# A change to a kernel

A Trainium2 kernel in raw Bass. Each change is traced through the code before it is run; then its result is given, and at the end why.

## The inputs

From the reference program:

~~~python
kernel_name = 'mk_flamingo_gated_d1_seqx_r4_717db2'
~~~

The reference program's inputs, by name, type and shape:

~~~text
x: float32 [4, 1024, 256]
ctx_1024: float32 [4, 64, 256]
g_xattn: float32 [1]
g_ffn: float32 [1]
L0_xattn_w_qs: float32 [16, 256, 64]
L0_xattn_w_ks: float32 [16, 256, 64]
L0_xattn_w_vs: float32 [16, 256, 64]
L0_xattn_w_proj: float32 [256, 1024]
L0_xattn_b_proj: float32 [256]
L0_ffn_gate_w: float32 [8, 256]
L0_ffn_w1: float32 [8, 256, 1024]
L0_ffn_w2: float32 [8, 1024, 256]
~~~

## The kernel

This version passes the check below. Parts that the changes do not touch are left out, as marked.

~~~python
from contextlib import ExitStack
import numpy as np
import concourse.bass as bass
from concourse import mybir
F32 = mybir.dt.float32
F16 = mybir.dt.float16
U32 = mybir.dt.uint32
I32 = mybir.dt.int32
ACT = mybir.ActivationFunctionType
ALU = mybir.AluOpType
AX = mybir.AxisListType
P = 128
B, L, D = 4, 1024, 256
M, H, DK = 64, 16, 64
E, F = 8, 1024
T = B * L
KD = D // P
NP = H // 2
TG = 4
G = TG * P
NG = T // G
GB = L // G
NS = NG * NP
FC = F // P
EPS = 1e-5
WS = 64.0
PS = 64.0
REGION = T + P
ROW = D + 2
NB = (2 * T + E * (P - 1)) // P
HELD = 1
BIG = 3.0e38
WN = 2 * KD * F
LAST = 6
WC = 8
def after(eng, sem, count):
    if isinstance(count, int) and count <= 0:
        return
    eng.wait_ge(sem, count)
def build(nc, x, ctxt, g_xattn, g_ffn, wq, wk, wv, wproj, bproj, gate, w1, w2, out):
    dram = dict(
        x=x, ctxt=ctxt, g_xattn=g_xattn, g_ffn=g_ffn, wq=wq, wk=wk, wv=wv, wproj=wproj, bproj=bproj, gate=gate, w1=w1, w2=w2,
        out=out,
        records=nc.dram_tensor("records", (E * REGION + P, ROW), F32, kind="Internal").ap(),
        w_split=nc.dram_tensor("w_split", (E, P, 2, WN), F16, kind="Internal").ap(),
    )
    with ExitStack() as keep:
        def sb(name, shape, dt):
            return keep.enter_context(nc.sbuf_tensor(name, shape, dt))
        ident = sb("ident", [P, P], F32)
        table = sb("table", [1, 2 * NB], I32)
        loads_base = sb("loads_base", [1, 8], F32)
        weights = nc.alloc_sbuf_tensor_at("weights", [P, E, 2, WN], F16, offset=nc.sbuf_base)
        sb("weights_held", [P, HELD, 2, WN], F16)
        with ExitStack() as stage_ctx:
            attention(nc, stage_ctx, dram, ident, table, weights)
        with ExitStack() as stage_ctx:
            experts(nc, stage_ctx, dram, ident, table, loads_base, weights)
def attention(nc, ctx, dram, ident, table, weights):
    x_groups = dram["x"].rearrange("b l d -> (b l) d").rearrange("(g p t) d -> g p t d", p=P, t=TG)
    out_groups = dram["out"][0:T, :].rearrange("(g p t) d -> g p t d", p=P, t=TG)
    records, w_split = dram["records"], dram["w_split"]
    def sb(name, shape, dt):
        return ctx.enter_context(nc.sbuf_tensor(name, shape, dt))
    def psum(name, shape):
        return ctx.enter_context(nc.psum_tensor(name, shape, F32))
    def sem(name):
        return ctx.enter_context(nc.semaphore(name))
    wq_h, wq_l = (sb(f"wq_{s}", [P, KD, H * DK], F16) for s in "hl")
    wp_h, wp_l = (sb(f"wp_{s}", [P, NP, D], F16) for s in "hl")
    kb_h, kb_l = (sb(f"kb_{s}", [P, B, NP, 2 * M], F16) for s in "hl")
    vb_h, vb_l = (sb(f"vb_{s}", [P, B, NP, 2, DK], F16) for s in "hl")
    gate_t = sb("gate_t", [P, KD, E], F32)
    bias_rows = sb("bias_rows", [1, 2, D], F16)
    ones = sb("ones", [P, P], F16)
    before = sb("before", [P, P], F16)
    iota_e = sb("iota_e", [P, TG, E], F32)
    e_off = sb("e_off", [P, TG, E], F32)
    tok_ids = sb("tok_ids", [P, TG], F32)
    minus_half = sb("minus_half", [P, TG], F32)
    pad_rec = sb("pad_rec", [P, ROW], F32)
    tanhs = sb("tanhs", [P, 2], F32)
    gains = sb("gains", [P, 2], F32)
    seen = sb("seen", [P, E], F32)
    seen_h = sb("seen_h", [P, E], F16)
    stage = sb("stage", [P, WN], F32)
    split = sb("split", [P, 2, WN], F16)
    ctx_sb = sb("ctx_sb", [P, 2, D], F32)
    gate_sb = sb("gate_sb", [E, D], F32)
    bias_sb = sb("bias_sb", [1, D], F32)
    xin = sb("xin", [P, 2, TG, D], F32)
    xres = sb("xres", [P, 2, TG, D], F32)
    stats = sb("stats", [P, 2, TG, 6], F32)
    mv = sb("mv", [P, 2, TG, 2], F32)
    vare = sb("vare", [P, 2, TG], F32)
    rstd = sb("rstd", [P, 2, TG], F32)
    shift = sb("shift", [P, 2, TG], F32)
    xn = sb("xn", [P, TG, D], F32)
    xt_h, xt_l = (sb(f"xt_{s}", [P, 2, KD, G], F16) for s in "hl")
    q32 = sb("q32", [P, NP, G], F32)
    q_h, q_l = (sb(f"q_{s}", [P, 2, G], F16) for s in "hl")
    smax = sb("smax", [P, 2, TG, 2], F32)
    ssub = sb("ssub", [P, 2, TG, 2, M], F32)
    ex = sb("ex", [P, 2, TG, 2 * M], F32)
    e_h, e_l = (sb(f"e_{s}", [P, 2, G], F16) for s in "hl")
    esum, rinv = (sb(n, [P, 2, TG, 2], F32) for n in ("esum", "rinv"))
    pn = sb("pn", [P, 2, TG, 2 * M], F32)
    r32 = sb("r32", [P, 2, G], F32)
    r_h, r_l = (sb(f"r_{s}", [P, 2, G], F16) for s in "hl")
    rec = sb("rec", [P, 2, 2, TG, ROW], F32)
    x2t = sb("x2t", [P, KD, G], F32)
    lg, lg2, cand, pos = (sb(n, [P, TG, E], F32) for n in ("lg", "lg2", "cand", "pos"))
    mask = sb("mask", [P, 2, TG, E], F32)
    mboth = sb("mboth", [P, TG, E], F16)
    mtiles = sb("mtiles", [P, E], F32)
    top = sb("top", [P, 2, TG], F32)
    choice = sb("choice", [P, 2, TG], F32)
    delta, edelta, wsum, wfirst = (sb(n, [P, TG], F32) for n in ("delta", "edelta", "wsum", "wfirst"))
    slot = sb("slot", [P, 2, 2, TG], U32)
    spare_slot = sb("spare_slot", [P, 1], U32)
    pad_first = sb("pad_first", [1, E], I32)
    wait_mark = sb("wait_mark", [P, 2], F32)
    steps_128 = sb("steps_128", [1, E, T // P], F32)
    under = sb("under", [1, E, T // P], F32)
    upto = sb("upto", [1, E, E], F32)
    cum = sb("cum", [1, E, E], F32)
    block_no = sb("block_no", [1, NB, E], F32)
    past = sb("past", [1, NB, E], F32)
    count1, blocks, ends = (sb(n, [1, E], F32) for n in ("count1", "blocks", "ends"))
    blk_e, blk_s = (sb(n, [1, NB], F32) for n in ("blk_e", "blk_s"))
    wq_sb = q32[:, 0:4, :].rearrange("p a g -> p (a g)")
    wp_sb = q32[:, 4:8, :].rearrange("p a g -> p (a g)").rearrange("p (c n) -> p c n", c=KD)
    ctx_t = x2t[:, :, :].rearrange("p k (b c m) -> p k b c m", b=B, c=2)
    wk_sb, wv_sb = (split[:, i, :].bitcast(F32) for i in range(2))
    wk_cols = rec[:, 0].rearrange("p c t w -> p (c t w)")[:, 0:KD * H * DK].rearrange("p (k n) -> p k n", k=KD)
    q_ps = [psum(f"q_ps{i}", [P, G]) for i in range(2)]
    s_ps = psum("s_ps", [P, TG, 2, M])
    pt_ps = psum("pt_ps", [P, G])
    ot_ps = psum("ot_ps", [P, G])
    pj_ps = psum("pj_ps", [P, TG, D])
    job_ps = psum("job_ps", [P, G])
    gain_in, gate_in, bias_in, ctx_in, wk_in, wv_in, wq_in, wp_in = (sem(n) for n in (
        "gain_in", "gate_in", "bias_in", "ctx_in", "wk_in", "wv_in", "wq_in", "wp_in"))
    stage_in = [sem(f"stage_in{i}") for i in range(2)]
    split_stored = [sem(f"split_stored{i}") for i in range(2)]
    x_in = [sem(f"x_in{i}") for i in range(2)]
    xres_in = [sem(f"xres_in{i}") for i in range(2)]
    records_in = [sem(f"records_in{i}") for i in range(2)]
    pads_in, x1_stored = sem("pads_in"), sem("x1_stored")
    base_set, consts_set, k_zeroed, v_zeroed, wk_laid, setup_ops, tanh_done = (sem(n) for n in (
        "base_set", "consts_set", "k_zeroed", "v_zeroed", "wk_laid", "setup_ops", "tanh_done"))
    ctx_tp, ctx_copied, gate_tp, gate_copied, wp_tp, wp_hi, wp_lo, wq_hi, wq_lo, bias_hi = (sem(n) for n in (
        "ctx_tp", "ctx_copied", "gate_tp", "gate_copied", "wp_tp", "wp_hi", "wp_lo", "wq_hi", "wq_lo", "bias_hi"))
    k_mm, k_hi, k_lo, v_mm, v_hi, v_lo = (sem(n) for n in ("k_mm", "k_hi", "k_lo", "v_mm", "v_hi", "v_lo"))
    ln1_ops, ln1_rstd, ln1_shift, xn_done, xt_tp, xt_hi, xt_lo = (sem(n) for n in ("ln1_ops", "ln1_rstd", "ln1_shift", "xn_done", "xt_tp", "xt_hi", "xt_lo"))
    q_mm, q_sb, q_hi, q_lo, s_mm, s_max, s_sub, e_x, pt_mm, e_hi, e_lo = (sem(n) for n in (
        "q_mm", "q_sb", "q_hi", "q_lo", "s_mm", "s_max", "s_sub", "e_x", "pt_mm", "e_hi", "e_lo"))
    e_sum, e_inv, p_nrm, ot_mm, r_mul, r_hi, r_lo, pj_mm = (sem(n) for n in (
        "e_sum", "e_inv", "p_nrm", "ot_mm", "r_mul", "r_hi", "r_lo", "pj_mm"))
    x1_done, ln2_ops, ln2_rstd, ln2_shift, ln2_done, rec_done, x2_tp, x2_copied = (sem(n) for n in (
        "x1_done", "ln2_ops", "ln2_rstd", "ln2_shift", "ln2_done", "rec_done", "x2_tp", "x2_copied"))
    lg_mm, lg_read, top_done, ed_done, m_done, pos_mm, pos_read, slots_done, route_ops = (sem(n) for n in (
        "lg_mm", "lg_read", "top_done", "ed_done", "m_done", "pos_mm", "pos_read", "slots_done", "route_ops"))
    split_hi, split_lo, pad_slots, table_ops = (sem(n) for n in ("split_hi", "split_lo", "pad_slots", "table_ops"))
    CONSTS = 12
    ROUTE = 17
    def pair_no(g, p):
        return g * NP + p
    def known(g, least):
        return not isinstance(g, int) or g >= least
    def has_next(g):
        return not isinstance(g, int) or g < NG - 1
    def at(ap, i, pattern, **sizes):
        return ap[i] if isinstance(i, int) else ap[bass.ds(i, 1)].rearrange(pattern, **sizes)
    def pieces(g, p):
        if isinstance(g, int) and g == 0:
            return range(2 * (p - 4), 2 * (p - 4) + 2) if p >= 4 else ()
        return (p,)
    def d_chunk(a, k):
        return a.rearrange("p (n k) -> p k n", k=KD)[:, k]
    def rows_by_head(w):
        return w.rearrange("h (p k) j -> p h (k j)", k=KD)
    def by_head(w_sb):
        return w_sb.rearrange("p (h n) -> p h n", h=H)
    def w_chunk(w_sb, k, first, n):
        return w_sb.rearrange("p (h k j) -> p k h j", h=H, k=KD)[:, k, first:first + n, :]
    def heads_of(wq, k, half):
        return wq[:, k, half * H * DK // 2:(half + 1) * H * DK // 2].rearrange("p (h j) -> p h j", j=DK)
    block = ctx.enter_context(nc.Block())
    @block.sync
    def _(sp):
        sp.dma_start(xin[:, 0], x_groups[0]).then_inc(x_in[0], 16)
        sp.dma_start(ctx_sb[:, :, :], dram["ctxt"].rearrange("(c b) m d -> (b m) c d", b=2)).then_inc(ctx_in, 16)
        sp.dma_start(by_head(wq_sb), rows_by_head(dram["wq"])).then_inc(wq_in, 16)
        sp.dma_start(by_head(wk_sb), rows_by_head(dram["wk"])).then_inc(wk_in, 16)
        sp.dma_start(gate_sb[:, :], dram["gate"]).then_inc(gate_in, 16)
        sp.dma_start(bias_sb[:, :], dram["bproj"].rearrange("(o d) -> o d", o=1)).then_inc(bias_in, 16)
        sp.dma_start(wp_sb, dram["wproj"].rearrange("(c p) n -> p c n", p=P)).then_inc(wp_in, 16)
        sp.dma_start(by_head(wv_sb), rows_by_head(dram["wv"])).then_inc(wv_in, 16)
        sp.dma_start(tanhs[:, 0:1], dram["g_xattn"].partition_broadcast(P)).then_inc(gain_in, 16)
        sp.dma_start(tanhs[:, 1:2], dram["g_ffn"].partition_broadcast(P)).then_inc(gain_in, 16)
        sp.dma_start(xin[:, 1], x_groups[1]).then_inc(x_in[1], 16)
        def load_w1(e):
            after(sp, split_lo, WC * e - WC // 2)
            sp.dma_start(stage[:, 0:WN // 2].rearrange("p (k f) -> p k f", k=KD),
                         at(dram["w1"], e, "o d f -> (o d) f").rearrange("(k p) f -> p k f", p=P)).then_inc(stage_in[0], 16)
        def load_w2(e):
            after(sp, split_lo, WC * e)
            sp.dma_start(stage[:, WN // 2:WN].rearrange("p (c d) -> p c d", c=FC),
                         at(dram["w2"], e, "o f d -> (o f) d").rearrange("(c p) d -> p c d", p=P)).then_inc(stage_in[1], 16)
        def load_residual(g, par):
            if known(g, 2):
                sp.wait_ge(x1_stored, 16 * (g - 1))
                sp.wait_ge(rec_done, g - 1)
            sp.dma_start(xres[:, par], at(x_groups, g, "o p t d -> (o p) t d")).then_inc(xres_in[par], 16)
        def load_x(g, par):
            sp.wait_ge(xn_done, g - 1)
            sp.dma_start(xin[:, par], at(x_groups, g, "o p t d -> (o p) t d")).then_inc(x_in[par], 16)
        def store_x1(g, par):
            sp.wait_ge(x1_done, g + 1)
            sp.dma_start(at(out_groups, g, "o p t d -> (o p) t d"), xres[:, par]).then_inc(x1_stored, 16)
        def store_split(e, half):
            done = WC * e + (half + 1) * WC // 2
            sp.wait_ge(split_hi, done)
            sp.wait_ge(split_lo, done)
            c = slice(half * WN // 2, (half + 1) * WN // 2)
            sp.dma_start(at(w_split, e, "o p s n -> (o p) s n")[:, :, c], split[:, :, c]).then_inc(split_stored[half], 16)
        def group(g, par):
            load_residual(g, par)
            if not isinstance(g, int) or g + 2 < NG:
                load_x(g + 2, par)
            if known(g, 1):
                store_x1(g - 1, 1 - par)
            if known(g, HELD):
                store_split(g, 0)
            if has_next(g):
                load_w1(g + 1)
            if known(g, HELD):
                store_split(g, 1)
            if has_next(g):
                load_w2(g + 1)
        load_w1(0)
        load_w2(0)
        for k in range(GB):
            group(k, k)
        with sp.Fori(1, B - 1) as b:
            for k in range(GB):
                group(b * GB + k, k)
        for k in range(GB):
            group(NG - GB + k, k)
        store_x1(NG - 1, 1)
        sp.wait_ge(pad_slots, 1)
        for e in range(E):
            first = sp.value_load(pad_first[0:1, e:e + 1], min_val=0, max_val=E * REGION)
            sp.dma_start(records[bass.ds(first, P), :], pad_rec[:, :]).then_inc(pads_in, 16)
        sp.wait_ge(pads_in, 16 * E)
        sp.wait_ge(x1_stored, 16 * NG)
        for half in range(2):
            sp.wait_ge(split_stored[half], 16 * (NG - HELD))
    @block.tensor
    def _(pe):
        pe.wait_ge(consts_set, 1)
        def x_transpose(g, k, bank):
            pe.wait_ge(xn_done, g + 1)
            for t in range(TG):
                last = nc.tensor.transpose(bank[:, t * P:(t + 1) * P], d_chunk(xn[:, t, :], k), ident[:, :])
            last.then_inc(xt_tp, 1)
        pe.wait_ge(ctx_in, 16)
        for k in range(KD):
            for c in range(2):
                o = (k * 2 + c) * P
                last = nc.tensor.transpose(s_ps[:].rearrange("p t h m -> p (t h m)")[:, o:o + P],
                                           d_chunk(ctx_sb[:, c, :], k), ident[:, :])
        last.then_inc(ctx_tp, 1)
        for k in range(KD):
            x_transpose(0, k, q_ps[k])
        pe.wait_ge(gate_in, 16)
        for k in range(KD):
            last = nc.tensor.transpose(ot_ps[:, k * E:(k + 1) * E], gate_sb[:, k * P:(k + 1) * P], ident[0:E, 0:E])
        last.then_inc(gate_tp, 1)
        def transpose_wp(part):
            pe.wait_ge(wp_in, 16)
            pe.wait_ge(gate_copied, 1)
            after(pe, wp_lo, part)
            for j in range(2):
                for c in range(KD):
                    o = (part * 2 + j) * P
                    last = nc.tensor.transpose(ot_ps[:, j * D + c * P:j * D + (c + 1) * P], wp_sb[:, c, o:o + P], ident[:, :])
            last.then_inc(wp_tp, 1)
        def project_k(p):
            pe.wait_ge(ctx_copied, 2)
            pe.wait_ge(wk_laid, 1)
            after(pe, k_lo, p)
            if p == 6:
                pe.wait_ge(xt_lo, KD + 1)
            if p == 7:
                pe.wait_ge(xt_lo, 2 * KD)
            for k in range(KD):
                last = nc.tensor.matmul(job_ps[:, 0:B * M], wk_cols[:, k, p * P:(p + 1) * P], ctx_t[:, k, :, 0, :],
                                        start=(k == 0), stop=(k == KD - 1))
            last.then_inc(k_mm, 1)
        def project_v(b):
            pe.wait_ge(wv_in, 16)
            for half in range(2):
                after(pe, v_lo, 2 * b + half - 1)
                for k in range(KD):
                    last = nc.tensor.matmul(pj_ps[:, 2 * half:2 * half + 2, :].rearrange("p a d -> p (a d)"),
                                            ctx_t[:, k, b, :, :].rearrange("p c m -> p (c m)"),
                                            w_chunk(wv_sb, k, half * H // 2, H // 2), start=(k == 0), stop=(k == KD - 1))
                last.then_inc(v_mm, 1)
# ... lines 311 to 322 left out
        def scores(b, n, p):
            pe.wait_ge(q_lo, n + 1)
            if isinstance(n, int) and n < NP:
                pe.wait_ge(k_lo, n + 1)
            after(pe, s_sub, n)
            for t in range(TG):
                for i, (qt, kt) in enumerate(((q_h, kb_h), (q_h, kb_l), (q_l, kb_h))):
                    last = nc.tensor.matmul(s_ps[:, t].rearrange("p h m -> p (h m)"), qt[:, p % 2, t * P:(t + 1) * P],
                                            kt[:, b, p, :] if isinstance(b, int)
                                            else kt[:, bass.ds(b, 1), p, :].rearrange("p o m -> p (o m)"),
                                            start=(i == 0), stop=(i == 2))
            last.then_inc(s_mm, 1)
        def transpose_probs(n, p):
            pe.wait_ge(p_nrm, n + 1)
            after(pe, e_lo, n)
            for t in range(TG):
                last = nc.tensor.transpose(pt_ps[:, t * P:(t + 1) * P], pn[:, p % 2, t, :], ident[:, :])
            last.then_inc(pt_mm, 1)
        def probs_v(b, n, p):
            pe.wait_ge(e_lo, n + 1)
            if isinstance(n, int) and n == 0:
                pe.wait_ge(v_lo, 2)
                pe.wait_ge(wp_lo, 4)
            after(pe, r_mul, n)
            for i, (vt, et) in enumerate(((vb_h, e_h), (vb_h, e_l), (vb_l, e_h))):
                last = nc.tensor.matmul(ot_ps[:, :], vt[:, b, p].rearrange("p h w -> p (h w)") if isinstance(b, int)
                                        else vt[:, bass.ds(b, 1), p].rearrange("p o h w -> p (o h w)"),
                                        et[:, p % 2, :], start=(i == 0), stop=(i == 2))
            last.then_inc(ot_mm, 1)
# ... lines 352 to 368 left out
        def x2_transpose(g, par, k):
            pe.wait_ge(ln2_done, g + 1)
            for t in range(TG):
                last = nc.tensor.transpose(job_ps[:, t * P:(t + 1) * P], rec[:, par, 0, t, k * P:(k + 1) * P], ident[:, :])
            last.then_inc(x2_tp, 1)
        def logits(g):
            pe.wait_ge(x2_copied, 2 * g + 2)
            for t in range(TG):
                for k in range(KD):
                    last = nc.tensor.matmul(job_ps[:, t * E:(t + 1) * E], x2t[:, k, t * P:(t + 1) * P], gate_t[:, k, :],
                                            start=(k == 0), stop=(k == KD - 1))
            last.then_inc(lg_mm, 1)
# ... lines 381 to 414 left out
            def back(lag):
                if p >= lag:
                    return b, g, p - lag
                return (b if k else b - 1), g - 1, p - lag + NP
# ... lines 419 to 472 left out
    def _(act):
        act.wait_ge(consts_set, 1)
        nc.scalar.activation(esum[:, 0, 0, 0:1], ident[:, 0:1], ACT.Exp)
        def ln1_apply(g, par, tiles=range(TG)):
            if tiles[0] == 0:
                act.wait_ge(ln1_shift, g)
                after(act, xt_tp, 2 * g)
            for t in tiles:
                last = nc.scalar.activation(xn[:, t, :], xin[:, par, t, :], ACT.Identity, bias=shift[:, 0, t:t + 1], scale=rstd[:, 0, t:t + 1])
            if tiles[-1] == TG - 1:
                last.then_inc(xn_done, 1)
        def split_x(g, par, k, bank):
            act.wait_ge(xt_tp, 2 * g + k + 1)
            if known(g, 2):
                act.wait_ge(q_mm, pair_no(g - 2, NP))
            nc.scalar.copy(xt_h[:, par, k, :], bank[:, :]).then_inc(xt_hi, 1)
        def split_wq(half):
            for k in range(KD):
                last = nc.scalar.mul(heads_of(wq_h, k, half), w_chunk(wq_sb, k, half * H // 2, H // 2), WS)
            last.then_inc(wq_hi, 1)
# ... lines 493 to 505 left out
        def split_k(p):
            act.wait_ge(k_mm, p + 1)
            if p == 0:
                act.wait_ge(k_zeroed, 2)
            for h in range(2):
                r = slice(h * M, (h + 1) * M)
                last = nc.scalar.copy(kb_h[r, :, p, r], job_ps[r, 0:B * M].rearrange("p (b m) -> p b m", b=B))
            last.then_inc(k_hi, 1)
        def split_v(b):
            if b == 0:
                act.wait_ge(v_zeroed, 2)
            for half in range(2):
                act.wait_ge(v_mm, 2 * b + half + 1)
                for h in range(2):
                    r = slice(h * M, (h + 1) * M)
                    last = nc.scalar.copy(vb_h[r, b, half * TG:half * TG + TG, h, :],
                                          pj_ps[r, 2 * half:2 * half + 2, :].rearrange("p a (q h j) -> p (a q) h j", q=2, h=2)[:, :, h, :])
                last.then_inc(v_hi, 1)
        def split_wp(part):
            act.wait_ge(wp_tp, part + 1)
            nc.scalar.mul(wp_h[:, 2 * part:2 * part + 2, :], ot_ps[:, :].rearrange("p (q d) -> p q d", q=2), WS).then_inc(wp_hi, 1)
        def copy_q(n, p):
            act.wait_ge(q_mm, n + 1)
            if isinstance(n, int) and n == 0:
                act.wait_ge(wq_lo, 2)
            if isinstance(n, int) and n == 4:
                act.wait_ge(wp_lo, 4)
            after(act, r_mul, n - NP + 1)
            nc.scalar.mul(q32[:, p, :], q_ps[p % 2][:, :], 1.0 / WS).then_inc(q_sb, 1)
            after(act, s_mm, n - 1)
            nc.scalar.mul(q_h[:, p % 2, :], q_ps[p % 2][:, :], 1.0 / WS).then_inc(q_hi, 1)
        def probs_hi(n, p):
            act.wait_ge(pt_mm, n + 1)
            after(act, ot_mm, n - 1)
            nc.scalar.mul(e_h[:, p % 2, :], pt_ps[:, :], PS).then_inc(e_hi, 1)
        def exps(n, p):
            act.wait_ge(s_sub, n + 1)
            after(act, p_nrm, n - 1)
            nc.scalar.activation(ex[:, p % 2].rearrange("p t m -> p (t m)"),
                                 ssub[:, p % 2].rearrange("p t h m -> p (t h m)"), ACT.Exp).then_inc(e_x, 1)
        def product_hi(n, p):
            act.wait_ge(r_mul, n + 1)
            after(act, pj_mm, n - 1)
            nc.scalar.copy(r_h[:, p % 2, :], r32[:, p % 2, :]).then_inc(r_hi, 1)
        def x2_copy(g, k):
            act.wait_ge(x2_tp, 2 * g + k + 1)
            if k == 0:
                after(act, lg_mm, g)
            nc.scalar.copy(x2t[:, k, :], job_ps[:, :]).then_inc(x2_copied, 1)
        def exp_delta(g):
            act.wait_ge(top_done, g + 1)
            nc.scalar.activation(edelta[:, :], delta[:, :], ACT.Exp).then_inc(ed_done, 1)
        def ln2_apply(g, par, scattered, tiles=range(TG)):
            if tiles[0] == 0:
                act.wait_ge(ln2_shift, g + 1)
                after(act, records_in[par], scattered)
            for t in tiles:
                last = nc.scalar.activation(rec[:, par, 0, t, 0:D], xres[:, par, t, :], ACT.Identity,
                                            bias=shift[:, 1, t:t + 1], scale=rstd[:, 1, t:t + 1])
            if tiles[-1] == TG - 1:
                last.then_inc(ln2_done, 1)
        def second_record(g, par):
            act.wait_ge(ln2_done, g + 1)
            nc.scalar.copy(rec[:, par, 1, :, 0:D], rec[:, par, 0, :, 0:D]).then_inc(rec_done, 1)
        def expert_hi(e, i):
            half = 2 * i // WC
            act.wait_ge(stage_in[half], 16 * e + 16)
            if known(e, HELD + 1):
                act.wait_ge(split_stored[half], 16 * (e - HELD))
            c = slice(i * WN // WC, (i + 1) * WN // WC)
            dst = weights[:, e] if isinstance(e, int) and e < HELD else split
            nc.scalar.mul(dst[:, 0, c], stage[:, c], WS).then_inc(split_hi, 1)
        def step(b, g, k, p, pairs_back=LAST):
# ... lines 579 to 649 left out
    def _(dve):
        for i, t in enumerate((kb_h, kb_l)):
            nc.vector.memset(t[:].rearrange("p b n m -> p (b n m)").bitcast(U32), 0).then_inc(k_zeroed, 1)
        nc.vector.memset(seen[:, :], 0.0)
        nc.vector.memset(seen_h[:, :], 0.0)
        def ln1(g, par):
            dve.wait_ge(x_in[par], 16 * (g // 2) + 16 if isinstance(g, int) else g)
            for t in range(TG):
                last = nc.vector.bn_stats(stats[:, 0, t, :], xin[:, par, t, :])
            last.then_inc(ln1_ops, 1)
        def ln1_moments(g):
            dve.wait_ge(ln1_ops, 3 * g + 1)
            after(dve, xn_done, g)
            nc.vector.memset(vare[:, 0, :], EPS)
            for t in range(TG):
                last = nc.vector.bn_aggr(mv[:, 0, t, :], stats[:, 0, t, :])
            last.then_inc(ln1_ops, 1)
            dve.wait_ge(ln1_ops, 3 * g + 2)
            nc.vector.tensor_tensor(vare[:, 0, :], vare[:, 0, :], mv[:, 0, :, 1], ALU.add).then_inc(ln1_ops, 1)
        def ln1_shift_of(g):
            dve.wait_ge(ln1_rstd, g + 1)
            nc.vector.scalar_tensor_tensor(shift[:, 0, :], mv[:, 0, :, 0], -1.0, rstd[:, 0, :], ALU.mult, ALU.mult).then_inc(ln1_shift, 1)
        def split_x(g, par, k, bank):
            dve.wait_ge(xt_hi, 2 * g + k + 1)
            nc.vector.tensor_tensor(xt_l[:, par, k, :], bank[:, :], xt_h[:, par, k, :], ALU.subtract).then_inc(xt_lo, 1)
        def split_wq(half):
            dve.wait_ge(wq_hi, half + 1)
            for k in range(KD):
                last = nc.vector.scalar_tensor_tensor(heads_of(wq_l, k, half), w_chunk(wq_sb, k, half * H // 2, H // 2), WS,
                                                      heads_of(wq_h, k, half), ALU.mult, ALU.subtract)
            last.then_inc(wq_lo, 1)
# ... lines 681 to 697 left out
        def split_k(p):
            dve.wait_ge(k_hi, p + 1)
            for h in range(2):
                r = slice(h * M, (h + 1) * M)
                last = nc.vector.tensor_tensor(kb_l[r, :, p, r], job_ps[r, 0:B * M].rearrange("p (b m) -> p b m", b=B),
                                               kb_h[r, :, p, r], ALU.subtract)
            last.then_inc(k_lo, 1)
        def split_v(b):
            for half in range(2):
                dve.wait_ge(v_hi, 2 * b + half + 1)
                for h in range(2):
                    r = slice(h * M, (h + 1) * M)
                    c = slice(half * TG, half * TG + TG)
                    last = nc.vector.tensor_tensor(vb_l[r, b, c, h, :],
                                                   pj_ps[r, 2 * half:2 * half + 2, :].rearrange("p a (q h j) -> p (a q) h j", q=2, h=2)[:, :, h, :],
                                                   vb_h[r, b, c, h, :], ALU.subtract)
                last.then_inc(v_lo, 1)
        def split_wp(part):
            dve.wait_ge(wp_hi, part + 1)
            nc.vector.scalar_tensor_tensor(wp_l[:, 2 * part:2 * part + 2, :], ot_ps[:, :].rearrange("p (q d) -> p q d", q=2), WS,
                                           wp_h[:, 2 * part:2 * part + 2, :], ALU.mult, ALU.subtract).then_inc(wp_lo, 1)
        def score_max(n, p):
            dve.wait_ge(s_mm, n + 1)
            nc.vector.tensor_reduce(smax[:, p % 2], s_ps[:, :, :, :], AX.X, ALU.max).then_inc(s_max, 1)
        def score_sub(n, p):
            dve.wait_ge(s_max, n + 1)
            after(dve, e_x, n - 1)
            nc.vector.tensor_tensor(ssub[:, p % 2], s_ps[:, :, :, :],
                                    smax[:, p % 2].unsqueeze(3).broadcast_to([P, TG, 2, M]), ALU.subtract).then_inc(s_sub, 1)
        def exp_sum(n, p):
            dve.wait_ge(e_x, n + 1)
            nc.vector.tensor_reduce(esum[:, p % 2], ex[:, p % 2].rearrange("p t (h m) -> p t h m", h=2), AX.X, ALU.add).then_inc(e_sum, 1)
            dve.wait_ge(e_sum, n + 1)
            after(dve, p_nrm, n - 1)
            nc.vector.reciprocal(rinv[:, p % 2], esum[:, p % 2]).then_inc(e_inv, 1)
        def probs_lo(n, p):
            dve.wait_ge(e_hi, n + 1)
            nc.vector.scalar_tensor_tensor(e_l[:, p % 2, :], pt_ps[:, :], PS, e_h[:, p % 2, :], ALU.mult, ALU.subtract).then_inc(e_lo, 1)
        def times_q(n, p):
            dve.wait_ge(ot_mm, n + 1)
            dve.wait_ge(q_sb, n + 1)
            after(dve, r_lo, n - 1)
            nc.vector.scalar_tensor_tensor(r32[:, p % 2, :], ot_ps[:, :], 1.0 / PS, q32[:, p, :], ALU.mult, ALU.mult).then_inc(r_mul, 1)
        def residual(g, par):
            dve.wait_ge(pj_mm, pair_no(g, NP))
            dve.wait_ge(xres_in[par], 16 * (g // 2) + 16 if isinstance(g, int) else g)
            nc.vector.scalar_tensor_tensor(xres[:, par], pj_ps[:, :, :], gains[:, 0:1], xres[:, par],
                                           ALU.mult, ALU.add).then_inc(x1_done, 1)
# ... lines 746 to 757 left out
        def ln2_shift_of(g):
            dve.wait_ge(ln2_rstd, g + 1)
            nc.vector.scalar_tensor_tensor(shift[:, 1, :], mv[:, 1, :, 0], -1.0, rstd[:, 1, :], ALU.mult, ALU.mult).then_inc(ln2_shift, 1)
        def expert_lo(e, i):
            dve.wait_ge(split_hi, WC * e + i + 1)
            c = slice(i * WN // WC, (i + 1) * WN // WC)
            dst = weights[:, e] if isinstance(e, int) and e < HELD else split
            nc.vector.scalar_tensor_tensor(dst[:, 1, c], stage[:, c], WS, dst[:, 0, c], ALU.mult, ALU.subtract).then_inc(split_lo, 1)
        def over_e(a):
            return a.unsqueeze(2).broadcast_to([P, TG, E])
        def choose(g, c):
            done = g * ROUTE + 6 * c
            def link(ins, i):
                ins.then_inc(route_ops, 1)
                dve.wait_ge(route_ops, done + i)
# ... lines 773 to 787 left out
        def place(g, par):
# ... lines 789 to 792 left out
            dve.wait_ge(ed_done, g + 1)
            nc.vector.tensor_scalar(wsum[:, :], edelta[:, :], 1.0, None, ALU.add).then_inc(route_ops, 1)
            nc.vector.tensor_reduce(mtiles[:, :], mboth[:, :, :].rearrange("p t e -> p e t"), AX.X, ALU.add).then_inc(route_ops, 1)
            dve.wait_ge(pos_read, g + 1)
# ... lines 797 to 806 left out
            nc.vector.tensor_copy(seen_h[:, :], seen[:, :])
            nc.vector.tensor_scalar(rec[:, par, 0, :, D + 1], wfirst[:, :], gains[:, 1:2], None, ALU.mult)
            nc.vector.scalar_tensor_tensor(rec[:, par, 1, :, D + 1], wfirst[:, :], gains[:, 1:2], edelta[:, :], ALU.mult, ALU.mult)
            for c in range(2):
                nc.vector.tensor_copy(rec[:, par, c, :, D].bitcast(U32), tok_ids[:, :])
            nc.vector.tensor_scalar(tok_ids[:, :], tok_ids[:, :], float(G), None, ALU.add).then_inc(slots_done, 1)
        def step(b, g, k, p, pairs_back=LAST):
            n = pair_no(g, p)
# ... lines 815 to 850 left out
        def ln1_of(b, g, k):
            if isinstance(b, int):
                ln1(g + 1, 1 - k)
                return
            par = 1 - k
            dve.wait_ge(x_in[par], (b + k) * 16 + 16)
            for t in range(TG):
                last = nc.vector.bn_stats(stats[:, 0, t, :], xin[:, par, t, :])
            last.then_inc(ln1_ops, 1)
        def residual_of(b, g, k):
            if isinstance(b, int):
                residual(g - 1, 1 - k)
                return
            par = 1 - k
            dve.wait_ge(pj_mm, pair_no(g - 1, NP))
            dve.wait_ge(xres_in[par], (b + k) * 16)
            nc.vector.scalar_tensor_tensor(xres[:, par], pj_ps[:, :, :], gains[:, 0:1], xres[:, par],
                                           ALU.mult, ALU.add).then_inc(x1_done, 1)
        for k in range(GB):
            for p in range(NP):
                step(0, k, k, p, pairs_back=min(LAST, k * NP + p))
            if k == 0:
                dve.wait_ge(tanh_done, 1)
                nc.vector.tensor_scalar(gains[:, :], tanhs[:, :], 1.0 / WS, None, ALU.mult).then_inc(setup_ops, 1)
                dve.wait_ge(setup_ops, 1)
        with dve.Fori(1, B - 1) as b:
            for k in range(GB):
                for p in range(NP):
                    step(b, b * GB + k, k, p)
        for k in range(GB):
            for p in range(NP):
                step(B - 1, NG - GB + k, k, p)
        for p in range(LAST):
            n = NS + p
            if p < 3:
                exp_sum(n - 3, NP + p - 3)
            if p < 1:
                score_max(n - 1, NP + p - 1)
                score_sub(n - 1, NP + p - 1)
            if p in (3, 4):
                choose(NG - 2, p - 3)
            if p == 5:
                place(NG - 2, 0)
            if p < 4:
                probs_lo(n - 4, NP + p - 4)
            if p < 5:
                times_q(n - 5, NP + p - 5)
        residual(NG - 1, 1)
        ln2(NG - 1, 1)
        ln2_shift_of(NG - 1)
        choose(NG - 1, 0)
        choose(NG - 1, 1)
        dve.wait_ge(pos_mm, NG)
        counts = job_ps[0:1, TG * E:(TG + 1) * E]
        nc.vector.tensor_copy(count1[:, :], counts).then_inc(table_ops, 1)
        nc.vector.tensor_tensor(pad_first[:, :], counts, e_off[0:1, 0, :], ALU.add).then_inc(pad_slots, 1)
        place(NG - 1, 1)
        dve.wait_ge(table_ops, 1)
        def link(ins, i):
            ins.then_inc(table_ops, 1)
            dve.wait_ge(table_ops, i)
        link(nc.vector.tensor_tensor(under[:, :, :], steps_128[:, :, :], count1[:, :].unsqueeze(2).broadcast_to([1, E, T // P]), ALU.is_lt), 2)
        link(nc.vector.tensor_reduce(blocks[:, :], under[:, :, :], AX.X, ALU.add), 3)
        link(nc.vector.tensor_tensor(cum[:, :, :], upto[:, :, :], blocks[:, :].unsqueeze(1).broadcast_to([1, E, E]), ALU.mult), 4)
        link(nc.vector.tensor_reduce(ends[:, :], cum[:, :, :], AX.X, ALU.add), 5)
        link(nc.vector.tensor_tensor(past[:, :, :], block_no[:, :, :], ends[:, :].unsqueeze(1).broadcast_to([1, NB, E]), ALU.is_ge), 6)
        link(nc.vector.tensor_reduce(blk_e[:, :], past[:, :, :], AX.X, ALU.add), 7)
        link(nc.vector.tensor_tensor(past[:, :, :], past[:, :, :], blocks[:, :].unsqueeze(1).broadcast_to([1, NB, E]), ALU.mult), 8)
        link(nc.vector.tensor_reduce(blk_s[:, :], past[:, :, :], AX.X, ALU.add), 9)
        link(nc.vector.tensor_tensor(blk_s[:, :], block_no[:, :, 0], blk_s[:, :], ALU.subtract), 10)
        link(nc.vector.tensor_scalar(blk_s[:, :], blk_s[:, :], float(P), None, ALU.mult), 11)
        link(nc.vector.scalar_tensor_tensor(blk_s[:, :], blk_e[:, :], float(REGION), blk_s[:, :], ALU.mult, ALU.add), 12)
        nc.vector.tensor_scalar(table[:, NB:2 * NB], blk_s[:, :], float(E * REGION), None, ALU.min).then_inc(table_ops, 1)
        nc.vector.tensor_scalar(table[:, 0:NB], blk_e[:, :], float(E - 1), None, ALU.min).then_inc(table_ops, 1)
        dve.wait_ge(table_ops, 14)
    @block.gpsimd
    def _(pool):
        nc.gpsimd.memset(ident[:, :], 0.0).then_inc(base_set, 1)
        nc.gpsimd.memset(ones[:, :], 1.0).then_inc(base_set, 1)
        nc.gpsimd.memset(before[:, :], 1.0).then_inc(base_set, 1)
        nc.gpsimd.memset(upto[:, :, :], 1.0).then_inc(base_set, 1)
        nc.gpsimd.memset(pad_rec[:, :], 0.0).then_inc(base_set, 1)
        pool.wait_ge(base_set, 5)
        nc.gpsimd.affine_select(out=ident[:, :], in_=ident[:, :], compare_op=ALU.not_equal, fill=1.0, base=0,
                                pattern=[[-1, P]], channel_multiplier=1).then_inc(consts_set, 1)
        nc.gpsimd.affine_select(out=before[:, :], in_=before[:, :], compare_op=ALU.is_gt, fill=0.0, base=0,
                                pattern=[[1, P]], channel_multiplier=-1).then_inc(consts_set, 1)
        nc.gpsimd.affine_select(out=upto[:, :, :], in_=upto[:, :, :], compare_op=ALU.is_ge, fill=0.0, base=0,
                                pattern=[[1, E], [-1, E]], channel_multiplier=0).then_inc(consts_set, 1)
        nc.gpsimd.memset(minus_half[:, :], -0.5).then_inc(consts_set, 1)
        def ln_rstd(i, g, ops, done):
            pool.wait_ge(ops, 3 * g + 3)
            nc.gpsimd.tensor_tensor(rstd[:, i, :], vare[:, i, :], minus_half[:, :], ALU.pow).then_inc(done, 1)
        def count_up(dst, pattern, channel):
            nc.gpsimd.iota(dst, pattern=pattern, base=0, channel_multiplier=channel,
                           allow_small_or_imprecise_dtypes=True).then_inc(consts_set, 1)
        pool.wait_ge(consts_set, 4)
        ln_rstd(0, 0, ln1_ops, ln1_rstd)
        for t in (vb_h, vb_l):
            nc.gpsimd.memset(t[:].rearrange("p b n h w -> p (b n h w)").bitcast(U32), 0).then_inc(v_zeroed, 1)
        nc.gpsimd.iota(pad_rec[:, D:D + 1].bitcast(U32), pattern=[[0, 1]], base=T, channel_multiplier=1).then_inc(consts_set, 1)
        nc.gpsimd.iota(spare_slot[:, :], pattern=[[0, 1]], base=E * REGION, channel_multiplier=1).then_inc(consts_set, 1)
        count_up(iota_e[:, :, :], [[0, TG], [1, E]], 0)
        count_up(e_off[:, :, :], [[0, TG], [REGION, E]], 0)
        count_up(tok_ids[:, :], [[1, TG]], TG)
        count_up(steps_128[:, :, :], [[0, E], [P, T // P]], 0)
        count_up(block_no[:, :, :], [[1, NB], [0, E]], 0)
        nc.gpsimd.memset(wait_mark[:, :], 0.0).then_inc(consts_set, 1)
        def split_q(n, p):
            pool.wait_ge(q_hi, n + 1)
            nc.gpsimd.tensor_tensor(q_l[:, p % 2, :], q32[:, p, :], q_h[:, p % 2, :], ALU.subtract).then_inc(q_lo, 1)
        def normalize(n, p):
            pool.wait_ge(e_inv, n + 1)
            after(pool, pt_mm, n - 1)
            nc.gpsimd.tensor_tensor(pn[:, p % 2].rearrange("p t (h m) -> p t h m", h=2), ex[:, p % 2].rearrange("p t (h m) -> p t h m", h=2),
                                    rinv[:, p % 2].unsqueeze(3).broadcast_to([P, TG, 2, M]), ALU.mult).then_inc(p_nrm, 1)
        def product_lo(n, p):
            pool.wait_ge(r_hi, n + 1)
            nc.gpsimd.tensor_tensor(r_l[:, p % 2, :], r32[:, p % 2, :], r_h[:, p % 2, :], ALU.subtract).then_inc(r_lo, 1)
        def scatter(g, par, i):
            if i == 0:
                pool.wait_ge(slots_done, g + 1)
                pool.wait_ge(rec_done, g + 1)
                nc.gpsimd.tensor_tensor(wait_mark[:, 1:2], wait_mark[:, 0:1], wait_mark[:, 0:1], ALU.add)
            c, t = i // TG, i % TG
            pool.indirect_dma_start(records, bass.IndirectOffsetOnAxis(slot[:, par, c, t:t + 1], 0),
                                    rec[:, par, c, t, :], None).then_inc(records_in[par], 16)
        def step(g, k, p, pairs_back=LAST):
            n = pair_no(g, p)
            if pairs_back >= 3:
                normalize(n - 3, (p - 3) % NP)
            split_q(n, p)
            if p == 3 and has_next(g):
                ln_rstd(0, g + 1, ln1_ops, ln1_rstd)
            if p == 7 and known(g, 1):
                ln_rstd(1, g - 1, ln2_ops, ln2_rstd)
            if p >= 5 and known(g, 2):
                scatter(g - 2, k, p - 5)
            if p < 5 and known(g, 3):
                scatter(g - 3, 1 - k, p + 3)
            if pairs_back >= 5:
                product_lo(n - 5, (p - 5) % NP)
        for g in range(GB + 1):
            for p in range(NP):
                step(g, g % 2, p, pairs_back=min(LAST, g * NP + p))
                if g == 0 and p == 2:
                    pool.wait_ge(consts_set, CONSTS)
                    pool.indirect_dma_start(dram["out"], bass.IndirectOffsetOnAxis(pad_rec[:, D:D + 1].bitcast(U32), 0), pad_rec[:, 0:D],
                                            None).then_inc(records_in[0], 16)
                    pool.indirect_dma_start(records, bass.IndirectOffsetOnAxis(spare_slot[:, :], 0), pad_rec[:, :],
                                            None).then_inc(records_in[1], 16)
        with pool.Fori(1, B - 1) as b:
            for k in range(GB):
                for p in range(NP):
                    step(b * GB + 1 + k, (1 + k) % 2, p)
        for p in range(NP):
            step(NG - 1, 1, p)
        for p in range(LAST - 1):
            if p < 3:
                normalize(NS + p - 3, NP + p - 3)
            product_lo(NS + p - 5, NP + p - 5)
            scatter(NG - 3, 1, p + 3)
        for i in range(2 * TG):
            scatter(NG - 2, 0, i)
            if i == 3:
                ln_rstd(1, NG - 1, ln2_ops, ln2_rstd)
        for i in range(2 * TG):
            scatter(NG - 1, 1, i)
        for par in range(2):
            pool.wait_ge(records_in[par], 16 + 32 * TG * B)
def experts(nc, ctx, dram, ident, table, loads_base, weights):
    records, out = dram["records"], dram["out"]
    def sb(name, shape, dt):
        return ctx.enter_context(nc.sbuf_tensor(name, shape, dt))
    def psum(name, shape):
        return ctx.enter_context(nc.psum_tensor(name, shape, F32))
    def sem(name):
        return ctx.enter_context(nc.semaphore(name))
    RB = 4
    sb("weights_rest", [P, E - HELD, 2, WN], F16)
    rows = sb("rows", [P, RB, ROW], F32)
    meta = sb("meta", [P, RB, 2], F32)
    xt_h, xt_l = (sb(f"bx_{s}", [P, 2, KD, P], F16) for s in "hl")
    w1_now = sb("w1_now", [P, 2, 2, KD * F], F16)
    hid = sb("hid", [P, 2, FC, P], F32)
    ht_h, ht_l = (sb(f"ht_{s}", [P, 2, FC, P], F16) for s in "hl")
    y = sb("y", [P, 2, D], F32)
    wait_mark = sb("b_wait_mark", [P, 2], F32)
    xt_ps = psum("bxt_ps", [P, 4, P])
    h_ps = [psum(f"h_ps{i}", [P, FC, P]) for i in range(2)]
    y_ps = [psum(f"y_ps{i}", [P, 512]) for i in range(2)]
    rows_in = [sem(f"rows_in{i}") for i in range(RB)]
    mark_set = sem("mark_set")
    loads = sem("weight_loads")
    xt_mm, x_hi, x_lo, meta_done, w1_ready, h_mm, h_act, h_hi, h_lo, y_mm, y_out, added = (sem(n) for n in (
        "xt_mm", "x_hi", "x_lo", "meta_done", "w1_ready", "h_mm", "h_act", "h_hi", "h_lo", "y_mm", "y_out", "added"))
    HEAD = RB
    TRIPS = (NB - HEAD - RB) // RB
    TAIL = HEAD + TRIPS * RB
    def run(eng, step):
        for i in range(HEAD):
            step(i, i % RB)
        with eng.Fori(1, 1 + TRIPS) as trip:
            for r in range(RB):
                step(trip * RB + r, r)
        for i in range(TAIL, NB):
            step(i, i % RB)
    def there(i):
        return not isinstance(i, int) or i < NB
    def before_now(i):
        return not isinstance(i, int) or i >= 0
    def expert_of(eng, i):
        return eng.value_load(table[0:1, i:i + 1] if isinstance(i, int) else table[0:1, bass.ds(i, 1)], min_val=0, max_val=E - 1)
    def weights_at(e, s, start, n):
        return weights[:, bass.ds(e, 1), s, start:start + n]
    def block_loads(i, r):
        if isinstance(i, int):
            return 16 * (i // RB + 1)
        return (i - r) * (16 // RB) + 16
    block = ctx.enter_context(nc.Block())
    @block.sync
    def _(sp):
        sp.wait_ge(loads, 1)
        for r in range(RB):
            sp.wait_ge(rows_in[r], 16)
        for e in range(HELD, E):
            sp.dma_start(weights[:, e], dram["w_split"][e]).then_inc(loads, 16)
            sp.wait_ge(loads, 1 + 16 * (e - HELD + 1))
    @block.tensor
    def _(pe):
        def transpose_x(i, r):
            pe.wait_ge(rows_in[r], block_loads(i, r))
            after(pe, x_lo, i)
            for k in range(KD):
                last = nc.tensor.transpose(xt_ps[:, k, :], rows[:, r, k * P:(k + 1) * P], ident[:, :])
            last.then_inc(xt_mm, 1)
        def hidden(i, r):
            pe.wait_ge(x_lo, i + 1)
            after(pe, h_act, i - 1)
            pe.wait_ge(w1_ready, i + 1)
            for c in range(FC):
                for j, (xt, s) in enumerate(((xt_h, 0), (xt_h, 1), (xt_l, 0))):
                    for k in range(KD):
                        last = nc.tensor.matmul(h_ps[r % 2][:, c, :], w1_now[:, r % 2, s, k * F + c * P:k * F + c * P + P],
                                                xt[:, r % 2, k, :],
                                                start=(j == 0 and k == 0), stop=(j == 2 and k == KD - 1))
            last.then_inc(h_mm, 1)
        def down(i, r, e):
            pe.wait_ge(h_lo, i + 1)
            after(pe, y_out, i - 1)
            for c in range(FC):
                for j, (ht, s) in enumerate(((ht_h, 0), (ht_h, 1), (ht_l, 0))):
                    last = nc.tensor.matmul(y_ps[r % 2][:, 0:D], ht[:, r % 2, c, :], weights_at(e, s, WN // 2 + c * D, D).rearrange("p o n -> p (o n)"),
                                            start=(c == 0 and j == 0), stop=(c == FC - 1 and j == 2))
            last.then_inc(y_mm, 1)
        def step(i, r):
            if there(i + 1):
                transpose_x(i + 1, (r + 1) % RB)
            hidden(i, r)
            if before_now(i - 1):
                down(i - 1, (r - 1) % RB, expert_of(pe, i - 1))
        transpose_x(0, 0)
        run(pe, step)
        down(NB - 1, (NB - 1) % RB, expert_of(pe, NB - 1))
    @block.scalar
    def _(act):
        def load_rows(i, r):
            first = act.value_load(table[0:1, NB + i:NB + i + 1] if isinstance(i, int) else table[0:1, bass.ds(i + NB, 1)],
                                   min_val=0, max_val=E * REGION)
            after(act, x_lo, i - RB + 1)
            after(act, meta_done, i - RB + 1)
            act.dma_start(rows[:, r, :], records[bass.ds(first, P), :]).then_inc(rows_in[r], 16)
        def x_high(i, r):
            act.wait_ge(xt_mm, i + 1)
            after(act, h_mm, i - 1)
            nc.scalar.copy(xt_h[:, r % 2], xt_ps[:, 0:KD, :]).then_inc(x_hi, 1)
        def silu(i, r):
            act.wait_ge(h_mm, i + 1)
            after(act, h_lo, i - 1)
            nc.scalar.activation(hid[:, r % 2], h_ps[r % 2][:, :, :], ACT.Silu, scale=1.0 / WS).then_inc(h_act, 1)
        def weigh(i, r):
            act.wait_ge(y_mm, i + 1)
            act.wait_ge(meta_done, i + 1)
            after(act, added, (i - 1) * 16)
            nc.scalar.mul(y[:, r % 2, :], y_ps[r % 2][:, 0:D], meta[:, r, 1:2]).then_inc(y_out, 1)
        def step(i, r):
            if there(i + 1):
                x_high(i + 1, (r + 1) % RB)
            if there(i + RB):
                load_rows(i + RB, r)
            silu(i, r)
            if before_now(i - 1):
                weigh(i - 1, (r - 1) % RB)
        for i in range(RB):
            load_rows(i, i)
        nc.scalar.activation(hid[:, 0, 0, 0:1], ident[:, 0:1], ACT.Silu)
        x_high(0, 0)
        run(act, step)
        weigh(NB - 1, (NB - 1) % RB)
    @block.vector
    def _(dve):
        def x_low(i, r):
            dve.wait_ge(rows_in[r], block_loads(i, r))
            after(dve, added, (i - RB + 1) * 16)
            nc.vector.tensor_copy(meta[:, r, :], rows[:, r, D:D + 2]).then_inc(meta_done, 1)
            dve.wait_ge(x_hi, i + 1)
            nc.vector.tensor_tensor(xt_l[:, r % 2], xt_ps[:, 0:KD, :], xt_h[:, r % 2], ALU.subtract).then_inc(x_lo, 1)
        def take_w1(i, r):
            e = expert_of(dve, i)
            dve.wait_ge(loads, e * 16 + 1)
            after(dve, h_mm, i - 1)
            nc.vector.tensor_copy(w1_now[:, r % 2], weights[:, bass.ds(e, 1), :, 0:KD * F].rearrange("p o s n -> p (o s) n")).then_inc(w1_ready, 1)
        def split_h(i, r):
            dve.wait_ge(h_act, i + 1)
            after(dve, y_mm, i - 1)
            nc.vector.tensor_copy(ht_h[:, r % 2], hid[:, r % 2]).then_inc(h_hi, 1)
            dve.wait_ge(h_hi, i + 1)
            nc.vector.tensor_tensor(ht_l[:, r % 2], hid[:, r % 2], ht_h[:, r % 2], ALU.subtract).then_inc(h_lo, 1)
        def step(i, r):
            if there(i + 1):
                x_low(i + 1, (r + 1) % RB)
                take_w1(i + 1, (r + 1) % RB)
            split_h(i, r)
        nc.vector.memset(loads_base[:, :], 0.0).then_inc(loads, 1)
        x_low(0, 0)
        take_w1(0, 0)
        run(dve, step)
    @block.gpsimd
    def _(pool):
        def step(i, r):
            pool.wait_ge(y_out, i + 1)
            after(pool, added, i * 16)
            pool.wait_ge(mark_set, i + 1)
            nc.gpsimd.tensor_tensor(wait_mark[:, 1:2], wait_mark[:, 0:1], wait_mark[:, 0:1], ALU.add).then_inc(mark_set, 1)
            pool.indirect_dma_start(out, bass.IndirectOffsetOnAxis(meta[:, r, 0:1].bitcast(U32), 0), y[:, r % 2, :], None,
                                    compute_op=ALU.add).then_inc(added, 16)
        nc.gpsimd.memset(wait_mark[:, :], 0.0).then_inc(mark_set, 1)
        run(pool, step)
        pool.wait_ge(added, 16 * NB)
def kernel(x, ctx_1024, g_xattn, g_ffn, L0_xattn_w_qs, L0_xattn_w_ks, L0_xattn_w_vs, L0_xattn_w_proj, L0_xattn_b_proj,
           L0_ffn_gate_w, L0_ffn_w1, L0_ffn_w2):
    import concourse.bacc as bacc
    from concourse.bass_utils import run_bass_kernel_spmd
    nc = bacc.Bacc("TRN2", target_bir_lowering=False, num_devices=1)
    given = dict(x=x, ctxt=ctx_1024, g_xattn=g_xattn, g_ffn=g_ffn, wq=L0_xattn_w_qs, wk=L0_xattn_w_ks, wv=L0_xattn_w_vs,
                 wproj=L0_xattn_w_proj, bproj=L0_xattn_b_proj, gate=L0_ffn_gate_w, w1=L0_ffn_w1, w2=L0_ffn_w2)
    arrays = {f"in_{n}": np.ascontiguousarray(a) for n, a in given.items()}
    inputs = {n: nc.dram_tensor(f"in_{n}", given[n].shape, F32, kind="ExternalInput").ap() for n in given}
    out = nc.dram_tensor("out", (T + P, D), F32, kind="ExternalOutput").ap()
    build(nc, out=out, **inputs)
    got = run_bass_kernel_spmd(nc, [arrays], core_ids=[0])
    return got.results[0]["out"][0:T].reshape(B, L, D)
~~~

## The check

Each version is built for the chip and then run in the instruction-level simulator with its race detector on. The run must end, and the outputs must be finite and agree with the reference within bounds. A version can fail by a data race, a semaphore race, a deadlock, NaN or inf, wrong values, a read of memory that it has not written, or a refusal by the build. The simulator fills memory that was never written with NaN and refuses most reads of bytes that still belong to an earlier tile. The race detector takes semaphore waits and drains, with what follows from them, as order. Queue order serves between TensorE's matmuls and transposes, except in the row-tile case below; on another engine it does not order a compute instruction's write after an earlier compute instruction's read, whatever the distance. It also counts as data races, when nothing orders them, two engines on one PSUM bank and 32-partition quadrant, reads included; two matmuls from different row tiles of one tiling mode into one bank and quadrant; and two Pool instructions in which different Q7 cores both read or both write the same 16 partitions, the cores being counted from each operand's start partition. A wait on an engine's compute instruction covers its earlier compute instructions. Most reads of SBUF or PSUM bytes last written under another tensor's name are refused, padding included.

## Change 1, to the kernel above

~~~diff
--- before.py
+++ after.py
@@ -52,11 +52,13 @@
         loads_base = sb("loads_base", [1, 8], F32)
         weights = nc.alloc_sbuf_tensor_at("weights", [P, E, 2, WN], F16, offset=nc.sbuf_base)
         sb("weights_held", [P, HELD, 2, WN], F16)
+        pad_rec = nc.alloc_sbuf_tensor_at("pad_rec", [P, ROW], F32, offset=227424)
+        spare_slot = nc.alloc_sbuf_tensor_at("spare_slot", [P, 1], U32, offset=228512)
         with ExitStack() as stage_ctx:
-            attention(nc, stage_ctx, dram, ident, table, weights)
+            attention(nc, stage_ctx, dram, ident, table, weights, pad_rec, spare_slot)
         with ExitStack() as stage_ctx:
-            experts(nc, stage_ctx, dram, ident, table, loads_base, weights)
-def attention(nc, ctx, dram, ident, table, weights):
+            experts(nc, stage_ctx, dram, ident, table, loads_base, weights, pad_rec, spare_slot)
+def attention(nc, ctx, dram, ident, table, weights, pad_rec, spare_slot):
     x_groups = dram["x"].rearrange("b l d -> (b l) d").rearrange("(g p t) d -> g p t d", p=P, t=TG)
     out_groups = dram["out"][0:T, :].rearrange("(g p t) d -> g p t d", p=P, t=TG)
     records, w_split = dram["records"], dram["w_split"]
@@ -78,7 +80,6 @@
     e_off = sb("e_off", [P, TG, E], F32)
     tok_ids = sb("tok_ids", [P, TG], F32)
     minus_half = sb("minus_half", [P, TG], F32)
-    pad_rec = sb("pad_rec", [P, ROW], F32)
     tanhs = sb("tanhs", [P, 2], F32)
     gains = sb("gains", [P, 2], F32)
     seen = sb("seen", [P, E], F32)
@@ -117,7 +118,6 @@
     choice = sb("choice", [P, 2, TG], F32)
     delta, edelta, wsum, wfirst = (sb(n, [P, TG], F32) for n in ("delta", "edelta", "wsum", "wfirst"))
     slot = sb("slot", [P, 2, 2, TG], U32)
-    spare_slot = sb("spare_slot", [P, 1], U32)
     pad_first = sb("pad_first", [1, E], I32)
     wait_mark = sb("wait_mark", [P, 2], F32)
     steps_128 = sb("steps_128", [1, E, T // P], F32)
@@ -1018,7 +1018,7 @@
             scatter(NG - 1, 1, i)
         for par in range(2):
             pool.wait_ge(records_in[par], 16 + 32 * TG * B)
-def experts(nc, ctx, dram, ident, table, loads_base, weights):
+def experts(nc, ctx, dram, ident, table, loads_base, weights, pad_rec, spare_slot):
     records, out = dram["records"], dram["out"]
     def sb(name, shape, dt):
         return ctx.enter_context(nc.sbuf_tensor(name, shape, dt))
@@ -1185,7 +1185,10 @@
             pool.indirect_dma_start(out, bass.IndirectOffsetOnAxis(meta[:, r, 0:1].bitcast(U32), 0), y[:, r % 2, :], None,
                                     compute_op=ALU.add).then_inc(added, 16)
         nc.gpsimd.memset(wait_mark[:, :], 0.0).then_inc(mark_set, 1)
+        tst = sem("tst")
+        pool.indirect_dma_start(records, bass.IndirectOffsetOnAxis(spare_slot[:, :], 0), pad_rec[:, :], None).then_inc(tst, 16)
         run(pool, step)
+        pool.wait_ge(tst, 16)
         pool.wait_ge(added, 16 * NB)
 def kernel(x, ctx_1024, g_xattn, g_ffn, L0_xattn_w_qs, L0_xattn_w_ks, L0_xattn_w_vs, L0_xattn_w_proj, L0_xattn_b_proj,
            L0_ffn_gate_w, L0_ffn_w1, L0_ffn_w2):
~~~

### Trace

1. The diff, hunk by hunk.
- `build`: `pad_rec` ([P, 258] F32, 1032 bytes) is placed at offset 227424 and `spare_slot` ([P, 1] U32, 4 bytes) at 228512. Both are passed to both stages.
- `attention`: the signature changes and its two `sb(...)` allocations of those names go.
- `experts`: the signature changes.
- `experts`, Pool: new semaphore `tst`; one indirect DMA scatters `pad_rec[:, :]` into `records` at the rows named by `spare_slot`, incrementing `tst` by 16. After `run(pool, step)` comes `pool.wait_ge(tst, 16)`.

2. Do the fixed addresses fit? 227424 + 1032 = 228456, below 228512. 228512 + 4 = 228516, below 224 KiB = 229376. There is no overlap between the two, and both offsets are multiples of 4 (227424 = 32 x 7107).

3. Do stack tensors reach 227424? With 32-byte padding, the persistent part is ident 512 + table 576 (2 x 71 x 4 = 568) + loads_base 32 + weights_held 16384 = 17504.
Attention, in declaration order:
- wq 8192, wp 8192, kb 16384, vb 16384: 49152.
- gate_t 64, bias_rows 1024, ones and before 512, iota_e and e_off 256, tok_ids and minus_half 64, four small 128: 51200.
- stage and split 32768, ctx_sb 2048, gate_sb and bias_sb 2048, xin and xres 16384: 104448.
- stats to shift 352, xn 4096, xt 8192, q32 16384, q 4096: 137568.
- smax 64, ssub 4096, ex 4096, e 4096, esum and rinv 128, pn 4096, r32 4096, r 4096: 162336.
- rec 16512, x2t 4096, four routing tensors 512, mask 256, mboth 64, mtiles 32, top and choice 64, four of 32, slot 64: 184064.
- pad_first and wait_mark 64, steps_128 and under 2048, upto and cum 512, block_no and past 4544, three of 32, two of 288: 191904.
The sum is 209408 above `nc.sbuf_base`. If the 16 KiB descriptor scratch lies below the base, the end is 225792 plus any small constants. That leaves 1632 bytes before 227424. The code does not print the base. Were the scratch at the top, the fixed tensors would lie in it; the Trainium skill gives its size and not its end, so this remains a residual risk.

4. Do experts' tensors reach it? 17504 + weights_rest 114688 = 132192. Rows 4128, meta 32, xt 2048, w1_now 16384, hid 8192, ht 8192, y 2048 and the mark 32 add 41056, giving 173248 above the base. The alias `weights` spans 131072 bytes. Neither touches 227424.

5. Who writes the operands before the new read? `nc.gpsimd.memset(pad_rec[:, :], 0.0)`, then the iota into column D, and the iota into `spare_slot`. All are in attention, under the same handles, and Pool waits `consts_set` to `CONSTS` = 12. The count is 4 early increments, 2 iotas, 5 `count_up`, 1 memset = 12. Nothing printed in either stage overwrites them. The last attention readers are the eight `records[bass.ds(first, P), :], pad_rec` stores, waited by `pads_in`, and two Pool scatters, covered by the final `records_in` waits. The new access is itself only a read. Uninitialised or foreign data closes here.

6. Is the DMA legal and in bounds? Pool issues an indirect SBUF to DRAM scatter with the same shapes as the existing one. The indices are E * REGION + p = 33792 .. 33919, all distinct, and `records` has 33792 + 128 = 33920 rows. It is in bounds.

7. Can `tst` be miscounted or hang? There is one increment of 16 and one wait of 16, both from Pool's program. The semaphore is created inside the block body through the same `sem` helper, so the exit stack releases it before the block. What that release emits is not shown; no unprinted clear is assumed. No other engine waits on it, so no wait cycle arises.

8. Who else touches rows 33792 .. 33919 of `records` in experts? The reader is `act.dma_start(rows[:, r, :], records[bass.ds(first, P), :])`, with `first` taken from `table[NB + i]`. The table gives `blk_s = (i - blocks before) * P + blk_e * REGION`, then `min(..., E * REGION)`. For a block past the last used one, `past` is 1 for every expert, so blk_e = 8 and blk_s is at least 33792, clamped to 33792. Such a block reads exactly the rows that the new scatter writes.

9. Do such blocks occur? The two choices of 4096 tokens give 8192 records. Used blocks are the sum of ceil(count / 128), from 64 to 71, against NB = 71. Reaching 71 needs 896 padding rows over eight experts, 112 each on average. With ordinary counts the mean is near 64 per expert, or about 68 blocks. So blocks around 68 .. 70 are very likely spare blocks. Their `load_rows` uses first = 33792.

10. Does something order the scatter before those loads? `load_rows(i, r)` waits `x_lo` and `meta_done` for i - 3; it never waits `tst`. For i = 68, issued in Act's step 64, the preceding `weigh(62)` waited `added` >= 976. That count comes from the accumulating DMAs. The scatter was issued earlier on Pool, but issue order is not landing order: the Trainium skill's DMA page states that two DMAs through the same engine are not ordered, and that the full completion count of a DMA is the ordering available. `added` is not the scatter's semaphore.

11. Could the strong ordering of a later semaphore write cover it? The same page says an increment lands after earlier writes from that SDMA engine. Sixteen `added` increments could then imply it in hardware, if both use all 16 engines. The race rule named in the check speaks of a wait on an engine's compute instruction covering its earlier compute instructions. Whether it extends to another DMA's data is not printed, so step 10 is softened: physically the collision is remote. By semaphore bookkeeping, though, no wait on `tst` precedes the read; the only one is at Pool's end, after every step.

12. Could the race be harmless in value? The scatter rewrites the same zeros and row ids T + p that attention stored there. Wrong values therefore close. The detector judges order, not equality of bytes.

13. Real blocks: the largest real start is in expert 7's region, and a region of 4224 rows holds at most 4096 records plus its pad. These reads stay below row 33792, so loads 0 .. 3, issued while the scatter is in flight, do not overlap it by actual address. If the destination is taken conservatively as all of `records`, they conflict outright.

14. Weighing. Memory placement is plausible, the operands are initialised and the semaphore count balances. The weak access is the new scatter into the spare rows of `records`, against Act's row loads of trailing blocks, with `tst` waited by nobody but Pool at its end. The forecast is a DRAM data race. The main doubt is whether later `added` waits are credited with covering the earlier scatter; the high placement is a smaller one.

Verdict before the run: it fails with a data race (chance of passing: 38 in 100).

### Result

The version passed the check.

## Why change 1 passed

A near version failed with a data race:

~~~text
RaceCondition: Single-core race (core 0)
WRITE(weights_49) without proper synchronization with prior op READ(pad_rec) that updates tst to 16, but this WRITE only waited on tst >= 0. Both are SDMA packets (numbered per (queue, engine) ring, over the whole run, in the order their producers registered them): prior is packets on SWDGE queue 0 (qPoolDynamic) engines 0,1,2,3,4,5,6,7,8,9,10,11,12,13,14,15 (#66 on engine 0); current is packets on HWDGE queue of SP (qSPDynamicHW) engines 0,1,2,3,4,5,6,7,8,9,10,11,12,13,14,15 (#70 on engine 0): different DMA queues, and nothing but a waited semaphore orders packets across queues. Remedy: wait  [cut]
[cut]
~~~

From that version to this one:

~~~diff
--- before.py
+++ after.py
@@ -53,6 +53,6 @@
         weights = nc.alloc_sbuf_tensor_at("weights", [P, E, 2, WN], F16, offset=nc.sbuf_base)
         sb("weights_held", [P, HELD, 2, WN], F16)
-        pad_rec = sb("pad_rec", [P, ROW], F32)
-        spare_slot = sb("spare_slot", [P, 1], U32)
+        pad_rec = nc.alloc_sbuf_tensor_at("pad_rec", [P, ROW], F32, offset=227424)
+        spare_slot = nc.alloc_sbuf_tensor_at("spare_slot", [P, 1], U32, offset=228512)
         with ExitStack() as stage_ctx:
             attention(nc, stage_ctx, dram, ident, table, weights, pad_rec, spare_slot)
~~~

The easiest thing to break is the reuse of the bytes behind the alias `weights`. It starts at `offset=nc.sbuf_base` and spans 8 x 2 x 4096 x 2 = 131072 bytes, while `weights_held` reserves only 16384.

In the near version `pad_rec` came directly after `weights_held`, hence most likely inside `weights[:, 1]`. The new scatter reads it in `experts` while SP runs `sp.dma_start(weights[:, e], ...)`, which waits `loads` and `rows_in` but not `tst`. The message names that pair: READ(pad_rec) updating `tst`, WRITE(weights_49), different queues.

`offset=227424` and `offset=228512` put both operands beyond the alias, so those loads no longer touch them. In the kernel before the change both tensors belonged to `attention`, and their reads were waited through `pads_in` and `records_in` before `experts` began.

The deciding rule is in the message: across DMA queues only a waited semaphore orders packets.

On `records`, block loads before the spare ones touch other rows. Spare loads come late, behind `added` waits. The DMA page says a semaphore increment lands after every earlier write from that SDMA engine. With scatter and adds likely on the same 16 Pool-queue engines, `added` likely covers the scatter. No run isolates this.

On a chip. No chip run of this version is shown, and a pass in the simulator leaves that open.

The trace in hindsight. Steps 10 and 14 went wrong. Step 10 reasoned "`added` is not the scatter's semaphore" and took that as missing order. Step 11 then had the rule that likely closes it, but set it aside because its extension to another DMA's data "is not printed". The DMA page does state it for every earlier write of the engine. The printed code supplies the rest: the scatter and the adds are both issued by `pool.indirect_dma_start` over 128 partitions, the scatter first, and `weigh(62)` waits `added` >= 976 before `load_rows(68)`. Step 13 had already cleared the early loads by address; its fallback of treating all of `records` as touched had no support.

Step 4 did reach the place that mattered, noting that the 131072-byte alias stays below 227424, but gave it one line and never named the SP weight loads as the hazard. The byte sums of steps 3 and 4 hold on recount.

To carry over. When a DMA read of a tensor is moved into a later stage, compare its address with every alias that this stage refills and find the wait between them. Before calling a race on a DMA write, check whether a waited later increment from the same queue and the same SDMA engines already covers it.
